# A change to a kernel

A Trainium2 kernel in raw Bass. Each change is traced through the code before it is run; then its result is given, and at the end why.

## The inputs

From the reference program:

~~~python
kernel_name = 'mk_xattn_ffn_d1_seqx_r4_51f25f'
~~~

The reference program's inputs, by name, type and shape:

~~~text
x: float32 [4, 512, 512]
itok_BxS_13_99985: int32 [4, 512]
ctx_2048: float32 [4, 512, 512]
L0_ffn_router_w: float32 [8, 512]
L0_ffn_wg: float32 [8, 512, 512]
L0_ffn_wu: float32 [8, 512, 512]
L0_ffn_wd: float32 [8, 512, 512]
~~~

## The kernel

This version passes the check below. Parts that the changes do not touch are left out, as marked.

~~~python
from contextlib import ExitStack
import concourse.bass as bass
from concourse import mybir
ALU = mybir.AluOpType
ACT = mybir.ActivationFunctionType
X = mybir.AxisListType.X
F32 = mybir.dt.float32
F32R = mybir.dt.float32r
BF16 = mybir.dt.bfloat16
F16 = mybir.dt.float16
I8 = mybir.dt.int8
I16 = mybir.dt.int16
I32 = mybir.dt.int32
U32 = mybir.dt.uint32
P = 128
N = 2048
D = 512
K = D // P
TILES = N // P
E1, E2 = 4, 8
B1 = TILES + E1 - 1
B2 = TILES + E2 - 1
MATS = 3 * E2
# ... lines 24 to 28 left out
SCRATCH_ROWS = FILLER_BLOCK + P
# ... lines 30 to 33 left out
EARLY, EARLY_AFTER = 5, 14
# ... lines 35 to 40 stand in the diff
GROUPS = [range(0, 3), range(3, EARLY), range(EARLY, FULL), range(9, 11), range(11, 15), range(15, 19), range(19, B2)]
EXTRA = (21, 22)
ORDER = [m for m in range(MATS) if m not in EXTRA]
ABOVE = 2
# ... lines 45 to 52 left out
EXTRA_TOTAL = {FIRST_PIECE[i] + SUM_PIECES: i for i in range(2)}
# ... lines 54 to 60 stand in the diff
            return stack[-1].enter_context(nc.sbuf_tensor(name, shape, dt))
# ... lines 62 to 68 stand in the diff
        x = [tile[:, :] for tile in x]
        hT_hi = sb("hT_hi", [P, D], F32R)
        p = sb("p", [P, D], F32)
# ... lines 72 to 78 stand in the diff
        before = sb("before", [P, P], F32)
# ... lines 80 to 95 left out
        earlier = sb("earlier", [P, E1 * TILES], F32)
        placed = sb("placed", [P, E1 * TILES], F32)
        place = sb("place", [P, TILES], F32)
# ... lines 99 to 107 left out
        router = sb("router", [P, K * E2], F32)
# ... lines 109 to 114 left out
        w_scale = sb("w_scale", [P, MATS], F32)
        stats = sb("stats", [P, 6], F32)
        moments = [sb(f"moments{i}", [P, 2], F32) for i in range(2)]
        var_eps = [sb(f"var_eps{i}", [P, 1], F32) for i in range(2)]
# ... lines 119 to 124 stand in the diff
        index_f = [sb(f"index_f{i}", [P, 1], F32) for i in range(2)]
        store_at = [sb(f"store_at{i}", [P, 1], I32) for i in range(ROWS)]
# ... lines 127 to 154 left out
        with ExitStack() as inner:
# ... lines 156 to 163 stand in the diff
        relu, relu2 = sb("relu", [P, D], F32), sb("relu2", [P, D], F32)
# ... lines 165 to 168 left out
        def spare(matrix, n, dt):
            first = matrix * K * D
            return ternary[:, first:first + n].bitcast(dt)
        row_hot = spare(12, TILES * P, F16).rearrange("p (t r) -> p t r", t=TILES)
        block_hot = spare(13, TILES * B1, F16).rearrange("p (t b) -> p t b", t=TILES)
# ... lines 174 to 179 stand in the diff
        def staged_of(i):
            return staged_early[i - 2] if i in (2, 3) else staged[i % 2][:, :]
        assert EXTRA[1] == MATS - 2
        extra = ctx_raw[E1 - 1]
        def cols_of(slots, col, n=1):
            if slots[0] < EARLY:
                tile, first = staged[slots[0] // 3], slots[0] % 3
            else:
                tile, first = late_rows, slots[0] - EARLY
            if len(slots) == 1:
                return tile[:, first * ROW + col:first * ROW + col + n]
# ... lines 191 to 197 stand in the diff
        rT_ps, d_ps = bank[7][:, 0:D // 4].bitcast(BF16), [bank[5], bank[6]]
        last_ps = [rT_ps[:, 0:P], tT_ps[:, 0:P]]
        router_ps = bank[4][:, 0:E2]
# ... lines 201 to 211 left out
        ctx_hi_ready, ctx_lo_ready = sem("ctx_hi_ready"), sem("ctx_lo_ready")
        router_sum_ready, router_mean_ready, centred = (
# ... lines 214 to 216 left out
        blocks_hot_ready, pool_hi_ready = sem("blocks_hot_ready"), sem("pool_hi_ready")
# ... lines 218 to 223 left out
        dve_part, act_part, cut_ready = sem("dve_part"), sem("act_part"), sem("cut_ready")
# ... lines 225 to 227 left out
        x_in_sem = [sem(f"x_in{i}") for i in range(RING)]
        stats_ready, moments_ready, var_ready, rstd1_ready = (
            sem(n) for n in ("stats_ready", "moments_ready", "var_ready", "rstd1_ready"))
        h_ready, hT_ready, hT_hi_ready, hT_lo_ready = (sem(n) for n in ("h_ready", "hT_ready", "hT_hi_ready", "hT_lo_ready"))
        a_ready, sil_ready, p_ready = (sem(n) for n in ("a_ready", "sil_ready", "p_ready"))
        pT_ready, pT_hi_ready, pT_lo_ready = (sem(n) for n in ("pT_ready", "pT_hi_ready", "pT_lo_ready"))
# ... lines 234 to 239 stand in the diff
        row_out = [sem(f"row_out{i}") for i in range(ROWS)]
        filler_out, masked_ready, late_token_ready = (sem(n) for n in ("filler_out", "masked_ready", "late_token_ready"))
        slots_ready, experts2_ready, blocks_ready = (sem(n) for n in ("slots_ready", "experts2_ready", "blocks_ready"))
        spread_ready, by_slot_ready = sem("spread_ready"), sem("by_slot_ready")
        x1_in = [sem(f"x1_in{s}") for s in range(B2)]
        first_sizes, sizes = sem("first_sizes"), sem("sizes")
# ... lines 246 to 256 left out
        def sizes_of(group):
            early = group_of(EARLY) - 1
# ... lines 259 to 263 left out
        def _(sp):
            sp.dma_start(token_ids[:, :], tokens_in).then_inc(token_in, 16)
            sp.dma_start(router[:, :], router_in).then_inc(router_landed, 16)
            def load_context(e):
                sp.dma_start(ctx_raw[e], ctx_in[e]).then_inc(ctx_in_sem[e], 16)
            def load_weights(i):
                if i in (2, 3):
                    sp.dma_start(staged_of(i), weights_in[ORDER[i]]).then_inc(staged_early_in[i - 2], 16)
# ... lines 272 to 278 stand in the diff
            load_weights(0)
            load_context(1)
            load_weights(1)
            sp.wait_ge(gathering, 2)
            load_context(2)
# ... lines 284 to 291 stand in the diff
                if i == 12:
                    heads = x1_rows[0:FILLER_BLOCK].rearrange("(e c) w -> c e w", c=CAP)
                    sp.dma_start(heads[0:P], filler[:, None, :].to_broadcast([P, E2, ROW])).then_inc(filler_out, 16)
                if i == FIRST_PIECE[0] + ABOVE + 1:
                    sp.wait_ge(ctx_lo_ready, E1)
# ... lines 297 to 300 left out
            def load(s):
                first = sp.value_load(base[s >= EARLY][s:s + 1, 0:1], min_val=0, max_val=SCRATCH_ROWS - P)
                sp.dma_start(cols_of([s], 0, ROW), x1_rows[bass.ds(first, P)]).then_inc(x1_in[s], 16)
            sp.wait_ge(slots_ready, 1)
            for b in range(EARLY_AFTER - ROWS + 1, EARLY_AFTER + 1):
# ... lines 306 to 312 stand in the diff
            for b in range(B1 - ROWS, B1):
                sp.wait_ge(row_out[b % ROWS], landed(b))
            sp.wait_ge(y_ready, B1)
            sp.wait_ge(filler_out, 32)
# ... lines 317 to 319 left out
        def _(pool):
# ... lines 321 to 357 left out
            def gather(b):
# ... lines 359 to 362 left out
                if b >= RING:
                    pool.wait_ge(x1_ready, b - RING + 1)
                pool.indirect_dma_start(x[b % RING], None, x_in,
                                        bass.IndirectOffsetOnAxis(ap=gather1[:, b:b + 1], axis=0),
                                        bounds_check=last_token, oob_is_err=False).then_inc(x_in_sem[b % RING], 16)
# ... lines 368 to 374 stand in the diff
                if b >= 2:
                    pool.wait_ge(p_ready, b - 1)
# ... lines 377 to 424 left out
            def place(b):
                if not 0 <= b < B1:
                    return
                if b >= ROWS:
                    pool.wait_ge(row_out[b % ROWS], landed(b - ROWS))
                pool.wait_ge(index_ready, b + 1)
                pool.tensor_scalar(store_at[b % ROWS][:, :], index_f[b % 2][:, :], pad1[:, b:b + 1], None, ALU.add)\
                    .then_inc(store_at_ready, 1)
            def store(b):
                if not 0 <= b < B1:
                    return
                pool.wait_ge(store_at_ready, b + 1)
                pool.wait_ge(norm2, norm2_at(b + 1))
                pool.indirect_dma_start(x1_rows, bass.IndirectOffsetOnAxis(ap=store_at[b % ROWS][:, :], axis=0),
                                        row[b % ROWS][:, :], None, bounds_check=last_place, oob_is_err=False)\
                    .then_inc(row_out[b % ROWS], 16)
# ... lines 441 to 454 left out
            pool.wait_ge(tables1_ready, 1)
# ... lines 456 to 465 stand in the diff
                slots = list(GROUPS[group])
                few = slice(slots[0], slots[-1] + 1)
                late = slots[0] >= EARLY
                first, n = (EARLY, B2 - EARLY) if late else (0, EARLY)
# ... lines 470 to 505 left out
            def scatter(b):
# ... lines 507 to 512 left out
                pool.indirect_dma_start(out, bass.IndirectOffsetOnAxis(ap=token, axis=0),
                                        cols_of([b], 0, D), None, bounds_check=last_token, oob_is_err=False)\
# ... lines 515 to 530 stand in the diff
# ... lines 531 to 541 left out
        def _(act):
# ... lines 543 to 549 stand in the diff
                    return
# ... lines 551 to 556 stand in the diff
# ... lines 557 to 559 left out
# ... lines 560 to 569 stand in the diff
# ... lines 570 to 575 left out
# ... lines 576 to 581 stand in the diff
                    act.wait_ge(extra_part, SCALE_PIECES * x + j)
                nc.scalar.activation(ternary[:, m * K * D + first:m * K * D + end].bitcast(I16),
                                     extra[:, first:end], ACT.Copy, scale=w_scale[:, m:m + 1])\
# ... lines 585 to 599 left out
            def silu(b):
                if not 0 <= b < B1:
                    return
                act.wait_ge(a_ready, b + 1)
# ... lines 604 to 618 stand in the diff
                act.wait_ge(hT_ready, b + 1)
                if b >= 1:
                    act.wait_ge(a_ready, b)
                nc.scalar.activation(hT_hi[:, :], hT_ps[:, :], ACT.Copy).then_inc(hT_hi_ready, 1)
# ... lines 623 to 691 left out
            for t in range(2, TICKS):
                evict_pT(t - 1)
                if t == 2:
# ... lines 695 to 702 stand in the diff
                    scale_part(t + ABOVE)
                if t in EXTRA_SCALES:
                    scale_piece(*EXTRA_SCALES[t])
                if t != B1 - 1:
                    sum_abs(min(t, B1 - 1) + 1 + ABOVE)
                if t in EXTRA_SUMS:
# ... lines 709 to 715 stand in the diff
# ... lines 716 to 741 left out
        def _(dve):
# ... lines 743 to 791 left out
            for first, end in HOT_TILES:
                wide = [P, end - first, P]
# ... lines 794 to 803 left out
            wide = [P, B1, E1 - 1]
# ... lines 805 to 819 left out
            dve.tensor_scalar(ebase16[:, :], iota[:, 0:E2], float(CAP // P), 1.0, ALU.mult,
                              ALU.add).then_inc(consts_ready, 1)
            router3 = router[:, :].rearrange("p (k e) -> p k e", k=K)
            dve.wait_ge(router_mean_ready, 1)
            link(dve.tensor_scalar(router_sum[:, :], router_ps, 1.0 / D, None, ALU.mult))
# ... lines 825 to 838 stand in the diff
                dve.tensor_scalar(w_mean[:, m:m + 1], mean_ps[:, 64 + 2 * i:65 + 2 * i], 1.0 / (D * D), EPS,
                                  ALU.mult, ALU.max).then_inc(w_mean_ready, 1)
            def scale_of(i):
                m = ORDER[i]
# ... lines 843 to 848 stand in the diff
                                  staged_of(i)[:, 0:DVE_COLS], w_scale[:, m:m + 1], None, ALU.mult)\
                    .then_inc(dve_part, 1)
            def limit(m):
                cols = slice(m * K * D, (m + 1) * K * D)
# ... lines 853 to 859 stand in the diff
                dve.wait_ge(extra_abs_ready, SUM_PIECES * (x + 1))
                dve.tensor_reduce(abs_sum[:, 2 * i + 1:2 * i + 2], extra_sum[:, SUM_PIECES * x:SUM_PIECES * (x + 1)],
                                  X, ALU.add).then_inc(extra_total_ready, 1)
# ... lines 863 to 897 left out
            def hT_rest(b):
# ... lines 899 to 901 left out
                dve.tensor_tensor(hT_lo[:, :], hT_ps[:, :], hT_hi[:, :].bitcast(F32), ALU.subtract)\
                    .then_inc(hT_lo_ready, 1)
            def gate(b):
# ... lines 905 to 911 stand in the diff
                    return
                dve.wait_ge(pT_hi_ready, b + 1)
                if b >= 1:
                    dve.wait_ge(y_ready, b)
                dve.tensor_tensor(pT_lo[:, :], pT_ps[:, :], pT_hi[:, :].bitcast(F32), ALU.subtract)\
                    .then_inc(pT_lo_ready, 1)
            def residual(b):
                if not 0 <= b < B1:
                    return
                dve.wait_ge(y_ready, b + 1)
                if b >= 2:
# ... lines 923 to 929 stand in the diff
                    return
                dve.wait_ge(x1_ready, b + 1)
                dve.tensor_scalar(row[b % ROWS][:, NEG:NEG + 1], ln2[b % 2][:, 0:1], -1.0 / D, None, ALU.mult)\
                    .then_inc(mean2_ready, 1)
            def largest(b):
                if not 0 <= b < B1:
                    return
# ... lines 937 to 952 stand in the diff
                dve.wait_ge(choice_ready, b + 1)
                if b >= 2:
                    dve.wait_ge(counted, b - 1)
                dve.tensor_scalar(onehot[b % 2][:, :], iota[:, 0:E2], best_at[:, 0:1], valid[:, b:b + 1],
                                  ALU.is_equal, ALU.mult).then_inc(onehot_ready, 1)
            def row_index(b):
                if not 0 <= b < B1:
                    return
                dve.wait_ge(ranked, b + 1)
                if b >= 2:
                    dve.wait_ge(store_at_ready, b - 1)
                dve.scalar_tensor_tensor(picked_rank[:, :], counts_ps, 1.0, onehot[b % 2][:, :], ALU.mult,
                                         ALU.mult, accum_out=index_f[b % 2][:, :]).then_inc(index_ready, 1)
# ... lines 966 to 1072 left out
            def quantise(b):
                if not 0 <= b < B2:
                    return
                dve.wait_ge(x1_in[b], 16)
                if b >= 2:
                    dve.wait_ge(tT_ready, b - 1)
                else:
                    dve.wait_ge(hT_ready, B1)
                dve.tensor_scalar(t8[b % 2][:, :], cols_of([b], 0, D), cols_of([b], NEG), cols_of([b], SCALE),
                                  ALU.add, ALU.mult).then_inc(t8_ready, 1)
# ... lines 1083 to 1173 left out
            aggregate(3)
# ... lines 1175 to 1194 stand in the diff
                    low_half(3, 0)
                next(interlude, None)
                largest(t - 2)
# ... lines 1198 to 1205 stand in the diff
                        extra_mean(EXTRA_MEAN[t], t + ABOVE)
                    scale_of(t + ABOVE)
                    if t in EXTRA_MEAN:
                        extra_scale(EXTRA_MEAN[t])
# ... lines 1210 to 1216 stand in the diff
                moments_of(t + 2)
                next(interlude, None)
# ... lines 1219 to 1228 left out
                if 2 < t != B1 - 1:
                    cut(t + ABOVE - 1)
# ... lines 1231 to 1259 stand in the diff
            product_scale(0)
            quantise(3)
# ... lines 1262 to 1294 left out
        def _(pe):
# ... lines 1296 to 1304 left out
            def table_part(first, end):
                for t in range(first, end):
                    last = pe.matmul(bank[6][:, 0:B1], row_hot[:, t, :], block_hot[:, t, :],
                                     start=(t == 0), stop=(t == TILES - 1))
                return last
            for i, (first, end) in enumerate(HOT_TILES):
                pe.wait_ge(hot_ready, i + 1)
                last = table_part(first, end)
# ... lines 1313 to 1318 left out
            def transpose1(ps, src):
# ... lines 1320 to 1326 stand in the diff
                        pe.wait_ge(ctx_lo_ready, 1)
                    if n == 1 and b == 1:
                        pe.wait_ge(ctx_lo_ready, e + 1)
                    if n == 2 and b in (0, 1):
                        pe.wait_ge(hT_lo_ready, b + 1)
# ... lines 1332 to 1341 stand in the diff
                    expert_of[b] = pe.value_load(expert1[0:1, b:b + 1], min_val=0, max_val=E1 - 1)
# ... lines 1343 to 1359 left out
            def first_product(b):
                if not 0 <= b < B1:
                    return
                if b < 2:
                    pe.wait_ge(hT_hi_ready, b + 1)
                    pe.wait_ge(ctx_hi_ready, b + 1)
                    pe.wait_ge(centred, 1)
                else:
                    pe.wait_ge(hT_lo_ready, b + 1)
                    pe.wait_ge(p_ready, b - 1)
                if 2 <= b < E1:
# ... lines 1371 to 1377 stand in the diff
                pe.wait_ge(p_ready, b + 1)
# ... lines 1379 to 1381 left out
            def second_product(b):
                if not 0 <= b < B1:
                    return
                ahead = None
                if b < B1 - 1:
                    pe.wait_ge(pT_lo_ready, b + 1)
                if b == B1 - 2:
                    def ahead():
                        transpose_p(B1 - 1)
                if b == B1 - 1:
                    pe.wait_ge(pT_hi_ready, B1)
                    def ahead():
# ... lines 1394 to 1413 stand in the diff
                last.then_inc(logits_ready, 1)
            def rank(b):
                if not 0 <= b < B1:
                    return
                pe.wait_ge(onehot_ready, b + 1)
                if b > EARLY_AFTER:
                    pe.wait_ge(counts_read, 1)
                pe.matmul(counts_ps, before16[:, :], onehot[b % 2][:, :], start=False, stop=True,
                          skip_group_check=True).then_inc(ranked, 1)
            def count_in(b):
                if not 0 <= b < B1:
                    return
                pe.wait_ge(index_ready, b + 1)
                pe.matmul(counts_ps, from16[:, :], onehot[b % 2][:, :], start=False, stop=True,
                          skip_group_check=True).then_inc(counted, 1)
            def transpose2(ps, src):
                for c in range(K // 2):
                    last = pe.transpose(ps[:, c * P:(c + 1) * P],
                                        src[:, 2 * c * P:2 * (c + 1) * P].bitcast(BF16), ident16[:, :])
                return last
            def product2(ps, left, e, kind, ahead=None):
                for k in range(K):
                    if k == K // 2 and ahead is not None:
                        ahead()
                    last = pe.matmul(ps[:, :], side(left[:, :], k),
# ... lines 1439 to 1479 left out
            def up_product(b):
# ... lines 1481 to 1483 left out
                    pe.wait_ge(prod_ready, b - 1)
# ... lines 1485 to 1491 stand in the diff
                    return
# ... lines 1493 to 1506 left out
            def down_product(b):
                if not 0 <= b < B2:
                    return
# ... lines 1510 to 1516 stand in the diff
# ... lines 1517 to 1519 left out
                ahead = None
                if b == B2 - 1:
                    def ahead():
# ... lines 1523 to 1544 left out
            for t in range(2, B1):
                transpose_p(t - 1)
                first_product(t)
# ... lines 1548 to 1581 stand in the diff
# ... lines 1582 to 1612 left out
def kernel(x, itok_BxS_13_99985, ctx_2048, L0_ffn_router_w, L0_ffn_wg, L0_ffn_wu, L0_ffn_wd):
# ... lines 1614 to 1616 left out
    def chunked(w):
        n = w.shape[0]
        w = w.transpose(0, 2, 1).reshape(n, K, P, w.shape[1])
        return np.ascontiguousarray(w.transpose(0, 2, 1, 3).reshape(n, P, -1))
    def paired(w):
# ... lines 1622 to 1632 stand in the diff
    nc = bacc.Bacc("TRN2", target_bir_lowering=False, num_devices=1, dynamic_dma_scratch_size=4096)
    args = [nc.dram_tensor(name, a.shape, mybir.dt.from_np(a.dtype), kind="ExternalInput").ap()
# ... lines 1635 to 1639 left out
~~~

## The check

Each version is built for the chip and then run in the instruction-level simulator with its race detector on. The run must end, and the outputs must be finite and agree with the reference within bounds. A version can fail by a data race, a semaphore race, a deadlock, NaN or inf, wrong values, a read of memory that it has not written, or a refusal by the build. The simulator fills memory that was never written with NaN and refuses most reads of bytes that still belong to an earlier tile.

## Change 1, to the kernel above

~~~diff
--- before.py
+++ after.py
@@ -35,6 +35,11 @@
 FULL = 9
 RUNS = 2 * E2 + 1
 DVE_COLS = 512
+FOLD = 5
+LEFT, RIGHT = E2, E2 + D
+WIDTH = D + 2 * E2
+CR_TICK = FOLD - 1
+SOLO = FOLD + 2 + 2
 RING, ROWS = 5, 3
 WARM_UP = (9, 3)
 TICKS, STEPS = B1 + 1, B2 + 5
@@ -54,7 +59,7 @@
 EXTRA_MEAN = {FIRST_PIECE[i] + SUM_PIECES + 1: i for i in range(2)}
 EXTRA_SCALES = {FIRST_PIECE[i] + SUM_PIECES + 1 + j: (i, j) for i in range(2) for j in range(SCALE_PIECES)}
 EXTRA_CUT = {FIRST_PIECE[i] + SUM_PIECES + 1 + SCALE_PIECES: i for i in range(2)}
-def moe_program(nc, x_in, tokens_in, ctx_in, router_in, weights_in, out):
+def moe_program(nc, x_in, tokens_in, ctx_in, ctx_rows_in, router_in, weights_in, out):
     with ExitStack() as whole:
         stack = [whole]
         def sb(name, shape, dt):
@@ -62,7 +67,8 @@
         def sem(name):
             return whole.enter_context(nc.semaphore(name))
         x1_rows = nc.dram_tensor("x1_rows", [SCRATCH_ROWS, ROW], F32).ap()
-        bank = [whole.enter_context(nc.psum_tensor(f"bank{i}", [P, D], F32)) for i in range(8)]
+        banks = whole.enter_context(nc.psum_tensor("banks", [P, 8 * D], F32))
+        bank = [banks[:, i * D:(i + 1) * D] for i in range(8)]
         ternary = sb("ternary", [P, MATS * K * D], BF16)
         staged = [sb(f"staged{i}", [P, K * D], F32) for i in range(2)]
         x = [sb(f"x{i}", [P, D], F32) for i in range(RING - 1)]
@@ -72,7 +78,6 @@
         pT_hi, pT_lo = sb("pT_hi", [P, D], F32R), sb("pT_lo", [P, D], F32R)
         row = [sb(f"row{i}", [P, ROW], F32) for i in range(ROWS)]
         squares = sb("squares", [P, D], F32)
-        x1T = sb("x1T", [P, D], F32)
         filler = sb("filler", [P, ROW], F32)
         ident = sb("ident", [P, P], F32)
         ident16 = sb("ident16", [P, P], BF16)
@@ -119,6 +124,8 @@
         rstd1 = [sb(f"rstd1_{i}", [P, 1], F32) for i in range(2)]
         ln2 = [sb(f"ln2_{i}", [P, 5], F32) for i in range(2)]
         best = sb("best", [P, 8], F32)
+        own_logits = [sb(f"own_logits{i}", [P, E2], F32) for i in range(2)]
+        summed = sb("summed", [P, E2], F32)
         best_at = sb("best_at", [P, 8], U32)
         onehot = [sb(f"onehot{i}", [P, E2], BF16) for i in range(2)]
         picked_rank = sb("picked_rank", [P, E2], F32)
@@ -156,8 +163,8 @@
             stack.append(inner)
             h = sb("h", [P, D], F32)
             hT_lo = sb("hT_lo", [P, D], F32R)
-            ctx_hi = sb("ctx_hi", [P, E1 * K * D], F32R)
-            ctx_lo = sb("ctx_lo", [P, E1 * K * D], F32R)
+            ctx_hi = sb("ctx_hi", [P, E1 * K * WIDTH], F32R)
+            ctx_lo = sb("ctx_lo", [P, E1 * K * WIDTH], F32R)
             stack.pop()
         t8 = [sb(f"t8_{i}", [P, D], I8) for i in range(2)]
         qT = [sb(f"qT{i}", [P, D], BF16) for i in range(2)]
@@ -174,6 +181,14 @@
         ones_wide = spare(14, 2 * E1 * TILES, F32)
         ctx_raw = [spare(16 + 2 * e, 2 * K * D, F32) for e in range(E1)]
         assert ORDER[-1] % 3 == 2
+        ctx_rows = [spare(m, 2 * K * D, F32) for m in (12, 14, 16, 20)]
+        early_home = spare(18, 2 * K * D // 2, F32)
+        x1T, router_pad = early_home[:, 0:D], early_home[:, D:D + P]
+        crT = early_home[:, D + P:D + 3 * P]
+        def whole_chunks(halves, e):
+            return halves[:, :].rearrange("p (e k w) -> p e k w", e=E1, k=K)[:, e, :, LEFT:RIGHT]
+        def beside(halves, first):
+            return halves[:, :].rearrange("p (e k w) -> p e k w", e=E1, k=K)[:, :, :, first:first + E2]
         staged_early = [spare(8, 2 * K * D, F32), spare(10, 2 * K * D, F32)]
         x.append(spare(X_MATRIX, 2 * D, F32))
         assert ORDER[X_MATRIX] == X_MATRIX and (B1 - 1) % RING < RING - 1 and X_USERS[-1] + 2 < X_MATRIX - ABOVE
@@ -191,7 +206,14 @@
             three = tile[:, first * ROW:(first + len(slots)) * ROW].rearrange("p (s c) -> p s c", c=ROW)
             return three[:, :, col:col + n]
         hT_ps, pT_ps, x1T_ps, y_ps = bank[0], bank[1], bank[2], bank[3]
-        a_ps = [bank[4], bank[5]]
+        cr_ps = bank[7][:, P:3 * P]
+        own_ps, carried_ps = bank[4][:, D // 2 - E2:D // 2], bank[3][:, D // 2:D // 2 + E2]
+        def a_ps(b):
+            return bank[4 + b % 2] if b < FOLD else banks[:, 4 * D + D // 2:5 * D + D // 2]
+        def y_of(b):
+            return y_ps if b < FOLD else banks[:, 2 * D + D // 2:3 * D + D // 2]
+        def chosen(t):
+            return [b for b in (t - 3,) if b < FOLD] + [b for b in (t - 2,) if b >= FOLD]
         counts_ps, mean_ps, logits_ps = bank[6][:, 0:E2], bank[6], bank[7]
         tT_ps = bank[0][:, 0:D // 4].bitcast(BF16)
         g_ps, u_ps = [bank[4], bank[3]], [bank[1], bank[2]]
@@ -234,6 +256,10 @@
         y_ready, x1_ready, mean2_ready, norm2 = (sem(n) for n in ("y_ready", "x1_ready", "mean2_ready", "norm2"))
         squares_ready, largest_ready = sem("squares_ready"), sem("largest_ready")
         x1T_ready, x1T_copied, logits_ready = (sem(n) for n in ("x1T_ready", "x1T_copied", "logits_ready"))
+        ctx_rows_in_sem = [sem(f"ctx_rows_in{e}") for e in range(E1)]
+        pad_ready, cr_ready, cr_copied, crT_ready, cr_halves_ready = (
+            sem(n) for n in ("pad_ready", "cr_ready", "cr_copied", "crT_ready", "cr_halves_ready"))
+        sides_ready, kept_ready, summed_ready = (sem(n) for n in ("sides_ready", "kept_ready", "summed_ready"))
         best_ready, choice_ready, onehot_ready = sem("best_ready"), sem("choice_ready"), sem("onehot_ready")
         ranked, index_ready, counted, counts_read = (sem(n) for n in ("ranked", "index_ready", "counted", "counts_read"))
         store_at_ready = sem("store_at_ready")
@@ -272,7 +298,7 @@
                     return
                 if i >= 4:
                     last = i - 4 if i < 6 else i - 2
-                    sp.wait_ge(dve_part, last + 1)
+                    sp.wait_ge(dve_part, min(last + 1, SOLO))
                     sp.wait_ge(act_part, last + 1)
                 sp.dma_start(staged_of(i), weights_in[ORDER[i]]).then_inc(staged_in[i % 2], 16)
             load_context(0)
@@ -284,8 +310,17 @@
             load_weights(2)
             load_weights(3)
             load_context(3)
+            def load_rows(e):
+                sp.wait_ge(ctx_lo_ready, (0, 0, 1, E1 - 1)[e]) if e > 1 else None
+                sp.dma_start(ctx_rows[e], ctx_rows_in[e]).then_inc(ctx_rows_in_sem[e], 16)
             for i in range(4, len(ORDER)):
                 load_weights(i)
+                if i == 5:
+                    load_rows(0)
+                    load_rows(1)
+                if i == 6:
+                    load_rows(2)
+                    load_rows(3)
                 if i == 5:
                     sp.wait_ge(made, 12)
                     sp.dma_start(x1_rows[FILLER_BLOCK:SCRATCH_ROWS], filler[:, :]).then_inc(filler_out, 16)
@@ -306,7 +341,6 @@
                 sp.wait_ge(row_out[b % ROWS], landed(b))
             for s in range(EARLY):
                 if s % 3 == 0:
-                    sp.wait_ge(dve_part, len(ORDER) - 1 + s // 3)
                     sp.wait_ge(act_part, len(ORDER) - 1 + s // 3)
                 load(s)
             sp.wait_ge(slots_ready, 2)
@@ -368,7 +402,15 @@
             def high_halves(e):
                 pool.wait_ge(ctx_lo_ready, e)
                 pool.wait_ge(ctx_in_sem[e], 16)
-                pool.tensor_copy(ctx_hi[:, e * K * D:(e + 1) * K * D], ctx_raw[e]).then_inc(pool_hi_ready, 1)
+                pool.tensor_copy(whole_chunks(ctx_hi, e), ctx_raw[e].rearrange("p (k d) -> p k d", k=K))\
+                    .then_inc(pool_hi_ready, 1)
+            def pad_router():
+                three = router_pad.rearrange("p (k e) -> p k e", k=K)
+                pool.wait_ge(ctx_lo_ready, 2)
+                pool.memset(router_pad, 0.0).then_inc(pad_ready, 1)
+                pool.wait_ge(centred, 1)
+                pool.wait_ge(pad_ready, 1)
+                pool.tensor_copy(three[:, :, 0:E2], router[:, :].rearrange("p (k e) -> p k e", k=K)).then_inc(pad_ready, 1)
             def inverse_deviation(b):
                 if not 0 <= b < B1:
                     return
@@ -456,10 +498,15 @@
             for t in range(TICKS):
                 if t >= 2:
                     gather(t + 3)
+                if t == 3:
+                    pad_router()
+                if t == FOLD + 3:
+                    place(FOLD)
+                    store(FOLD)
                 if t < B1:
                     quantising(t - 2)
-                    place(t - 3)
-                    store(t - 3)
+                    place(chosen(t)[0])
+                    store(chosen(t)[0])
                 if t >= 2:
                     inverse_deviation(t + 2)
             def factors_of(group):
@@ -515,16 +562,14 @@
                     .then_inc(out_done, 16)
             deviation_of(B1 - 2)
             roots_of(B1 - 2)
-            place(B1 - 3)
             scale_of(B1 - 2)
             ratio_of(B1 - 2)
-            store(B1 - 3)
+            place(B1 - 2)
+            store(B1 - 2)
             deviation_of(B1 - 1)
-            place(B1 - 2)
+            place(B1 - 1)
             roots_of(B1 - 1)
-            store(B1 - 2)
             scale_of(B1 - 1)
-            place(B1 - 1)
             ratio_of(B1 - 1)
             store(B1 - 1)
             for u in range(STEPS):
@@ -543,7 +588,7 @@
             act.preload_act_table(ACT.Silu)
             def high_halves(e):
                 act.wait_ge(ctx_in_sem[e], 16)
-                nc.scalar.activation(ctx_hi[:, e * K * D:(e + 1) * K * D], ctx_raw[e], ACT.Copy)\
+                nc.scalar.activation(whole_chunks(ctx_hi, e), ctx_raw[e].rearrange("p (k d) -> p k d", k=K), ACT.Copy)\
                     .then_inc(ctx_hi_ready, 1)
             def sum_abs(i):
                 if i >= len(ORDER):
@@ -551,6 +596,10 @@
                 m = ORDER[i]
                 if m == X_MATRIX:
                     act.wait_ge(x1_ready, X_USERS[-1] + 1)
+                if m == 12:
+                    act.wait_ge(crT_ready, E1 // 2)
+                if m == 18:
+                    act.wait_ge(logits_ready, FOLD)
                 if m > EXTRA[1]:
                     act.wait_ge(extra_part, SCALE_PIECES * len(EXTRA))
                 if i in (2, 3):
@@ -560,10 +609,10 @@
                 nc.scalar.activation(ternary[:, m * K * D:(m + 1) * K * D], staged_of(i), ACT.Abs,
                                      accum_out=abs_sum[:, 2 * i:2 * i + 1]).then_inc(abs_ready, 1)
             def scale_part(i):
-                m = ORDER[i]
+                m, first = ORDER[i], DVE_COLS if i < SOLO else 0
                 act.wait_ge(w_scale_ready, i + 1)
-                nc.scalar.activation(ternary[:, m * K * D + DVE_COLS:(m + 1) * K * D].bitcast(I16),
-                                     staged_of(i)[:, DVE_COLS:], ACT.Copy, scale=w_scale[:, m:m + 1])\
+                nc.scalar.activation(ternary[:, m * K * D + first:(m + 1) * K * D].bitcast(I16),
+                                     staged_of(i)[:, first:], ACT.Copy, scale=w_scale[:, m:m + 1])\
                     .then_inc(act_part, 1)
             def sum_piece(x, j):
                 n = K * D // SUM_PIECES
@@ -576,6 +625,8 @@
             def scale_piece(x, j):
                 m, first, end = EXTRA[x], EXTRA_CUTS[j], EXTRA_CUTS[j + 1]
                 act.wait_ge(extra_scale_ready, x + 1)
+                if x == 0 and j == 0:
+                    act.wait_ge(crT_ready, E1 // 2)
                 if j == 0:
                     act.wait_ge(extra_abs_ready, SUM_PIECES * (x + 1))
                 else:
@@ -604,15 +655,21 @@
                 act.wait_ge(rstd1_ready, b + 1)
                 if b >= 1:
                     act.wait_ge(pT_ready, b)
-                nc.scalar.activation(p[:, :], a_ps[b % 2][:, :], ACT.Silu, scale=rstd1[b % 2][:, :])\
-                    .then_inc(sil_ready, 1)
+                nc.scalar.activation(p[:, :], a_ps(b), ACT.Silu, scale=rstd1[b % 2][:, :]).then_inc(sil_ready, 1)
             def evict_x1T(b):
-                if not 0 <= b < B1:
+                if not 0 <= b < FOLD:
                     return
                 act.wait_ge(x1T_ready, b + 1)
                 if b >= 1:
                     act.wait_ge(logits_ready, b)
-                nc.scalar.activation(x1T[:, :], x1T_ps[:, :], ACT.Copy).then_inc(x1T_copied, 1)
+                else:
+                    act.wait_ge(ctx_lo_ready, 2)
+                nc.scalar.activation(x1T, x1T_ps[:, :], ACT.Copy).then_inc(x1T_copied, 1)
+            def copy_cr(pair):
+                act.wait_ge(cr_ready, pair + 1)
+                if pair >= 1:
+                    act.wait_ge(crT_ready, pair)
+                nc.scalar.activation(crT, cr_ps, ACT.Copy).then_inc(cr_copied, 1)
             def evict_hT(b):
                 if not 0 <= b < B1:
                     return
@@ -695,8 +752,12 @@
                     sum_abs(2 + ABOVE)
                 square(t - 2)
                 silu(t)
+                if t == CR_TICK:
+                    copy_cr(0)
                 evict_x1T(t - 2)
                 evict_hT(t + 1)
+                if t == CR_TICK + 1:
+                    copy_cr(1)
                 if t == 2:
                     scale_part(3)
                 if t < B1:
@@ -709,7 +770,6 @@
                     sum_piece(*EXTRA_SUMS[t])
             evict_tT(0)
             square(B1 - 1)
-            evict_x1T(B1 - 1)
             scale_part(B1 + ABOVE)
             evict_tT(1)
             copy_by_slot(0)
@@ -825,14 +885,44 @@
             dve.tensor_tensor(router3, router3, router_sum[:, None, :].to_broadcast([P, K, E2]),
                               ALU.subtract).then_inc(centred, 1)
             def low_half(e, part):
-                first = part * K * D // 2
-                cols = slice(e * K * D + first, e * K * D + first + K * D // 2)
+                two = slice(part * K // 2, (part + 1) * K // 2)
                 if part == 0:
                     dve.wait_ge(*((ctx_hi_ready, e + 1) if e < 2 else (pool_hi_ready, e - 1)))
-                ins = dve.tensor_tensor(ctx_lo[:, cols], ctx_raw[e][:, first:first + K * D // 2],
-                                        ctx_hi[:, cols].bitcast(F32), ALU.subtract)
+                ins = dve.tensor_tensor(whole_chunks(ctx_lo, e)[:, two],
+                                        ctx_raw[e].rearrange("p (k d) -> p k d", k=K)[:, two],
+                                        whole_chunks(ctx_hi, e)[:, two].bitcast(F32), ALU.subtract)
                 if part == 1:
                     ins.then_inc(ctx_lo_ready, 1)
+            def sides_of_router():
+                wide = [P, E1, K, E2]
+                chunks = router[:, :].rearrange("p (k e) -> p k e", k=K)[:, None, :, :].to_broadcast(wide)
+                dve.tensor_copy(beside(ctx_hi, 0), chunks).then_inc(sides_ready, 1)
+                dve.wait_ge(sides_ready, 1)
+                dve.tensor_tensor(beside(ctx_lo, 0), chunks, beside(ctx_hi, 0).bitcast(F32), ALU.subtract)\
+                    .then_inc(sides_ready, 1)
+            def cr_halves(pair):
+                two = slice(2 * pair, 2 * pair + 2)
+                made_of = cr_ps.rearrange("p (e k w) -> p e k w", e=2, k=K)[:, :, :, 0:E2]
+                high, low = (beside(halves, RIGHT)[:, two] for halves in (ctx_hi, ctx_lo))
+                dve.wait_ge(crT_ready, pair + 1)
+                dve.tensor_copy(high, made_of).then_inc(cr_halves_ready, 1)
+                dve.wait_ge(cr_halves_ready, 2 * pair + 1)
+                dve.tensor_tensor(low, made_of, high.bitcast(F32), ALU.subtract).then_inc(cr_halves_ready, 1)
+            def keep_logits(b):
+                if not FOLD <= b < B1:
+                    return
+                dve.wait_ge(sil_ready, b + 1)
+                if b >= FOLD + 2:
+                    dve.wait_ge(summed_ready, b - FOLD - 1)
+                dve.tensor_copy(own_logits[b % 2][:, :], own_ps).then_inc(kept_ready, 1)
+            def sum_logits(b):
+                if not FOLD <= b < B1:
+                    return
+                dve.wait_ge(y_ready, b + 1)
+                dve.wait_ge(kept_ready, b - FOLD + 1)
+                if b > FOLD:
+                    dve.wait_ge(choice_ready, b)
+                dve.tensor_tensor(summed[:, :], carried_ps, own_logits[b % 2][:, :], ALU.add).then_inc(summed_ready, 1)
             def mean_of(i):
                 m = ORDER[i]
                 dve.wait_ge(mean_ready, i + 1)
@@ -843,6 +933,8 @@
                 dve.wait_ge(w_mean_ready, i + 1)
                 dve.reciprocal(w_scale[:, m:m + 1], w_mean[:, m:m + 1]).then_inc(w_scale_ready, 1)
             def scale_part(i):
+                if i >= SOLO:
+                    return
                 m = ORDER[i]
                 dve.wait_ge(w_scale_ready, i + 1)
                 dve.tensor_scalar(ternary[:, m * K * D:m * K * D + DVE_COLS].bitcast(I16),
@@ -853,7 +945,8 @@
                 dve.tensor_scalar(ternary[:, cols], ternary[:, cols].bitcast(I16), 1.0, -1.0, ALU.min, ALU.max)\
                     .then_inc(cut_ready, 1)
             def cut(i):
-                dve.wait_ge(dve_part, i + 1)
+                if i < SOLO:
+                    dve.wait_ge(dve_part, i + 1)
                 dve.wait_ge(act_part, i + 1)
                 limit(ORDER[i])
             def extra_total(x, i):
@@ -905,7 +998,7 @@
                 if not 0 <= b < B1:
                     return
                 dve.wait_ge(sil_ready, b + 1)
-                dve.scalar_tensor_tensor(p[:, :], a_ps[b % 2][:, :], rstd1[b % 2][:, :], p[:, :],
+                dve.scalar_tensor_tensor(p[:, :], a_ps(b), rstd1[b % 2][:, :], p[:, :],
                                          ALU.mult, ALU.mult).then_inc(p_ready, 1)
             def pT_rest(b):
                 if not 0 <= b < B1:
@@ -923,7 +1016,7 @@
                     dve.wait_ge(norm2, norm2_at(b - 1))
                 if b >= ROWS:
                     dve.wait_ge(row_out[b % ROWS], landed(b - ROWS))
-                dve.scalar_tensor_tensor(row[b % ROWS][:, 0:D], y_ps[:, :], 1.0, x[b % RING], ALU.mult,
+                dve.scalar_tensor_tensor(row[b % ROWS][:, 0:D], y_of(b), 1.0, x[b % RING], ALU.mult,
                                          ALU.add, accum_out=ln2[b % 2][:, 0:1]).then_inc(x1_ready, 1)
             def negative_mean(b):
                 if not 0 <= b < B1:
@@ -937,16 +1030,21 @@
                 dve.wait_ge(squares_ready, b + 1)
                 dve.tensor_scalar(squares[:, :], squares[:, :], 0.0, 1e-37, ALU.max, ALU.max,
                                   accum_out=ln2[b % 2][:, 3:4]).then_inc(largest_ready, 1)
+            def logits_of(b):
+                return logits_ps[:, 0:E2] if b < FOLD else summed[:, :]
             def top_logits(b):
                 if not 0 <= b < B1:
                     return
-                dve.wait_ge(logits_ready, b + 1)
-                dve.max(best[:, :], logits_ps[:, 0:E2]).then_inc(best_ready, 1)
+                if b < FOLD:
+                    dve.wait_ge(logits_ready, b + 1)
+                else:
+                    dve.wait_ge(summed_ready, b - FOLD + 1)
+                dve.max(best[:, :], logits_of(b)).then_inc(best_ready, 1)
             def choice(b):
                 if not 0 <= b < B1:
                     return
                 dve.wait_ge(best_ready, b + 1)
-                dve.max_index(best_at[:, :], best[:, :], logits_ps[:, 0:E2]).then_inc(choice_ready, 1)
+                dve.max_index(best_at[:, :], best[:, :], logits_of(b)).then_inc(choice_ready, 1)
             def one_hot(b):
                 if not 0 <= b < B1:
                     return
@@ -1175,20 +1273,31 @@
             variance(3)
             early, factors = early_slots(), mean_products()
             for t in range(2, TICKS):
-                interlude = early if t == EARLY_AFTER + 4 else iter(())
+                interlude = early if t == EARLY_AFTER + 3 else iter(())
+                first, *second = chosen(t)
+                sum_logits(t - 2)
                 residual(t - 2)
-                top_logits(t - 3)
+                if t == FOLD + 3:
+                    row_index(FOLD)
+                top_logits(first)
                 negative_mean(t - 2)
                 next(interlude, None)
-                choice(t - 3)
+                choice(first)
                 next(interlude, None)
-                one_hot(t - 3)
+                one_hot(first)
                 next(interlude, None)
+                for b in second:
+                    top_logits(b)
                 normalise(t + 1)
+                for b in second:
+                    choice(b)
+                    one_hot(b)
                 if t == 3:
                     low_half(3, 1)
                 next(interlude, None)
                 pT_rest(t - 1)
+                if t in (CR_TICK + 1, CR_TICK + 2):
+                    cr_halves(t - CR_TICK - 1)
                 if t == 2:
                     mean_of(3)
                     scale_of(3)
@@ -1198,8 +1307,11 @@
                 next(interlude, None)
                 if t == 2:
                     scale_part(3)
+                if t == 3:
+                    sides_of_router()
                 next(interlude, None)
                 gate(t)
+                keep_logits(t)
                 if t < B1:
                     mean_of(t + ABOVE)
                     if t in EXTRA_MEAN:
@@ -1210,7 +1322,7 @@
                     scale_part(t + ABOVE)
                 next(interlude, None)
                 if t < B1:
-                    row_index(t - 3)
+                    row_index(first)
                 next(interlude, None)
                 hT_rest(t + 1)
                 next(interlude, None)
@@ -1231,29 +1343,22 @@
                 if t == B1 - 2:
                     cut(t + ABOVE)
             quantise(0)
-            row_index(B1 - 3)
+            row_index(B1 - 2)
+            sum_logits(B1 - 1)
             residual(B1 - 1)
+            top_logits(B1 - 1)
             negative_mean(B1 - 1)
-            quantise(1)
+            choice(B1 - 1)
             mean_of(B1 + ABOVE)
             scale_of(B1 + ABOVE)
-            next(factors)
-            top_logits(B1 - 2)
-            next(factors)
-            choice(B1 - 2)
-            next(factors)
-            one_hot(B1 - 2)
+            one_hot(B1 - 1)
+            quantise(1)
             for _ in factors:
                 pass
+            row_index(B1 - 1)
             largest(B1 - 1)
-            row_index(B1 - 2)
-            scale_part(B1 + ABOVE)
-            top_logits(B1 - 1)
-            choice(B1 - 1)
-            one_hot(B1 - 1)
             quantise(2)
             cut(B1 + ABOVE)
-            row_index(B1 - 1)
             product_of(0)
             first_factors()
             largest_product(0)
@@ -1320,7 +1425,7 @@
                 for k in range(K):
                     last = pe.transpose(ps[:, k * P:(k + 1) * P], src[:, k * P:(k + 1) * P], ident[:, :])
                 return last
-            def product1(ps, hi, lo, e, b=None, ahead=None):
+            def product1(pieces, hi, lo, e, b=None, ahead=None):
                 pairs = [(hi, ctx_hi), (hi, ctx_lo), (lo, ctx_hi)]
                 for n, (left, right) in enumerate(pairs):
                     if n == 1 and b == 0:
@@ -1332,10 +1437,39 @@
                     if n == 2 and ahead is not None:
                         ahead()
                     for k in range(K):
-                        last = pe.matmul(ps[:, :], left[:, k * P:(k + 1) * P],
-                                         right[:, bass.ds(e * (K * D) + k * D, D)],
-                                         start=(n == 0 and k == 0), stop=(n == 2 and k == K - 1))
+                        for ps, first, columns in pieces:
+                            last = pe.matmul(ps, left[:, k * P:(k + 1) * P],
+                                             right[:, bass.ds(e * (K * WIDTH) + k * WIDTH + first, columns)],
+                                             start=(n == 0 and k == 0), stop=(n == 2 and k == K - 1))
                 return last
+            def columns_of(b, second):
+                half = D // 2
+                if b < FOLD:
+                    return [(y_ps[:, :] if second else bank[4 + b % 2][:, :], LEFT, D)]
+                if second:
+                    return [(bank[2][:, half:], LEFT, half), (bank[3][:, 0:half + E2], LEFT + half, half + E2)]
+                return [(bank[4][:, half - E2:], 0, half + E2), (bank[5][:, 0:half], LEFT + half, half)]
+            def cr_products(pair):
+                pe.wait_ge(pad_ready, 2)
+                if pair == 0:
+                    pe.wait_ge(choice_ready, CR_TICK - 2)
+                else:
+                    pe.wait_ge(cr_halves_ready, 2 * pair)
+                for i in range(2):
+                    pe.wait_ge(ctx_rows_in_sem[2 * pair + i], 16)
+                    for k in range(K):
+                        for g in range(K):
+                            last = pe.matmul(cr_ps[g * 32:(g + 1) * 32, i * P:(i + 1) * P],
+                                             router_pad[:, k * 32:(k + 1) * 32],
+                                             ctx_rows[2 * pair + i][:, k * D + g * P:k * D + (g + 1) * P],
+                                             start=(k == 0), stop=(k == K - 1))
+                last.then_inc(cr_ready, 1)
+            def cr_transposes(pair):
+                pe.wait_ge(cr_copied, pair + 1)
+                pe.wait_ge(choice_ready, CR_TICK + pair - 1)
+                for i in range(2):
+                    last = pe.transpose(cr_ps[:, i * P:(i + 1) * P], crT[:, i * P:(i + 1) * P], ident[:, :])
+                last.then_inc(crT_ready, 1)
             expert_of = {}
             def load_expert(b):
                 if 0 <= b < B1:
@@ -1371,7 +1505,13 @@
                     pe.wait_ge(ctx_lo_ready, expert_of[b] + 1)
                 if b == E1:
                     pe.wait_ge(ctx_lo_ready, E1)
-                product1(a_ps[b % 2], hT_hi, hT_lo, expert_of[b], b).then_inc(a_ready, 1)
+                if b >= FOLD:
+                    pe.wait_ge(p_ready, b)
+                if b > FOLD:
+                    pe.wait_ge(kept_ready, b - FOLD)
+                if b == FOLD:
+                    pe.wait_ge(sides_ready, 2)
+                product1(columns_of(b, False), hT_hi, hT_lo, expert_of[b], b).then_inc(a_ready, 1)
             def transpose_p(b):
                 if not 0 <= b < B1:
                     return
@@ -1394,20 +1534,27 @@
                         pe.wait_ge(pT_lo_ready, B1)
                 if b >= 1:
                     pe.wait_ge(x1_ready, b)
-                product1(y_ps, pT_hi, pT_lo, expert_of[b], ahead=ahead).then_inc(y_ready, 1)
+                if b == FOLD:
+                    pe.wait_ge(x1T_copied, FOLD)
+                    pe.wait_ge(cr_halves_ready, E1)
+                product1(columns_of(b, True), pT_hi, pT_lo, expert_of[b], ahead=ahead).then_inc(y_ready, 1)
             def transpose_x1(b):
-                if not 0 <= b < B1:
+                if not 0 <= b < FOLD:
                     return
                 pe.wait_ge(x1_ready, b + 1)
                 if b >= 1:
                     pe.wait_ge(x1T_copied, b)
                 transpose1(x1T_ps, row[b % ROWS]).then_inc(x1T_ready, 1)
             def logits(b):
-                if not 0 <= b < B1:
+                if not 0 <= b < FOLD:
                     return
                 pe.wait_ge(x1T_copied, b + 1)
                 if b >= 1:
                     pe.wait_ge(choice_ready, b)
+                if b + 2 >= CR_TICK:
+                    pe.wait_ge(cr_copied, min(b + 3 - CR_TICK, E1 // 2))
+                if b + 2 > CR_TICK:
+                    pe.wait_ge(cr_halves_ready, 2 * (b + 2 - CR_TICK))
                 for k in range(K):
                     last = pe.matmul(logits_ps[:, 0:E2], x1T[:, k * P:(k + 1) * P],
                                      router[:, k * E2:(k + 1) * E2], start=(k == 0), stop=(k == K - 1))
@@ -1485,7 +1632,7 @@
                 if b == 0:
                     pe.wait_ge(pT_lo_ready, B1)
                 if b == 1:
-                    pe.wait_ge(x1T_copied, B1)
+                    pe.wait_ge(x1_ready, B1)
                 product2(u_ps[b % 2], qT[b % 2], ffn_expert[b], 1).then_inc(u_ready, 1)
             def transpose_r(b):
                 if not 0 <= b < B2:
@@ -1510,7 +1657,7 @@
                 pe.wait_ge(rT_ready, b + 1)
                 if b == 0:
                     pe.wait_ge(cut_ready, MATS)
-                    pe.wait_ge(p_ready, B1 - 1)
+                    pe.wait_ge(p_ready, B1)
                 elif b == B2 - 2:
                     pe.wait_ge(prod_ready, B2 - 1)
                 elif b == B2 - 1:
@@ -1548,34 +1695,38 @@
                 load_expert(t + 1)
                 if t == 2:
                     sum_mean(3)
-                rank(t - 3)
+                if t == CR_TICK:
+                    cr_products(0)
+                if t in (CR_TICK + 1, CR_TICK + 2):
+                    cr_transposes(t - CR_TICK - 1)
+                if t == FOLD + 3:
+                    count_in(FOLD)
+                rank(chosen(t)[0])
                 transpose_x1(t - 2)
                 transpose_h(t + 1)
                 sum_mean(t + ABOVE)
+                if t == CR_TICK + 1:
+                    cr_products(1)
                 second_product(t - 1)
                 logits(t - 2)
-                count_in(t - 3)
-            transpose_x1(B1 - 2)
+                count_in(chosen(t)[0])
+                if t == FOLD + 2:
+                    rank(FOLD)
             second_product(B1 - 1)
-            rank(B1 - 3)
-            logits(B1 - 2)
-            count_in(B1 - 3)
+            rank(B1 - 2)
+            count_in(B1 - 2)
             transpose_q(0)
             load_ffn_expert(0)
-            transpose_x1(B1 - 1)
             sum_mean(B1 + ABOVE)
+            rank(B1 - 1)
             gate_product(0)
-            logits(B1 - 1)
-            rank(B1 - 2)
             transpose_q(1)
             spread_means(0)
-            count_in(B1 - 2)
             up_product(0)
             load_ffn_expert(1)
-            rank(B1 - 1)
+            count_in(B1 - 1)
             gate_product(1)
             transpose_q(2)
-            count_in(B1 - 1)
             up_product(1)
             load_ffn_expert(2)
             gate_product(2)
@@ -1622,11 +1773,16 @@
         n = w.shape[0]
         w = w.transpose(0, 2, 1).reshape(n, K // 2, P, 2, w.shape[1])
         return np.ascontiguousarray(w.transpose(0, 2, 1, 3, 4).reshape(n, P, -1))
+    def by_rows(w):
+        n = w.shape[0]
+        w = w.reshape(n, K, P, w.shape[2]).transpose(0, 2, 1, 3)
+        return np.ascontiguousarray(w.reshape(n, P, -1))
     wg, wu, wd = (np.asarray(w) for w in (L0_ffn_wg, L0_ffn_wu, L0_ffn_wd))
     arrays = {
         "x_rows": np.ascontiguousarray(np.asarray(x).reshape(N, D)),
         "token_ids_in": np.ascontiguousarray(np.asarray(itok_BxS_13_99985).reshape(TILES, P).T),
         "ctx_chunks": chunked(np.asarray(ctx_2048)),
+        "ctx_rows": by_rows(np.asarray(ctx_2048)),
         "router_chunks": chunked(np.asarray(L0_ffn_router_w)[None])[0],
         "weight_chunks": paired(np.stack([wg, wu, wd], axis=1).reshape(MATS, D, D)),
     }
~~~

### Trace

1. Hunks, in order.
- Constants: FOLD=5, LEFT=8, RIGHT=520, WIDTH=528, CR_TICK=4, SOLO=9.
- A new input `ctx_rows_in`; the banks become slices of one PSUM tensor `banks`; `x1T` leaves its own SBUF tensor.
- New `own_logits`, `summed`; `ctx_hi`/`ctx_lo` widened; new homes inside `ternary` (12, 14, 16, 20, and 18).
- New views `a_ps(b)`, `y_of(b)`, `cr_ps`, `own_ps`, `carried_ps`, and the list `chosen(t)`; twelve semaphores.
- SP: row loads and capped `dve_part` waits. Pool: `pad_router` and shifted place/store.
- ACT: guards on 12, 18 and 21, whole-matrix scaling from i=9, `copy_cr`.
- DVE: sides, halves, kept and summed logits, a reordered tail. PE: split products, cr products and transposes, reordered rank/count. Host: `by_rows`.

2. Mathematics. `chunked` gives chunk k row p, column o = w[o, kP+p]; `by_rows` gives w[kP+p, j]. `cr_products` computes, for quadrant g, sum over o of router[o,e]·w[o, gP+j], which is (ctx·router) transposed. After the transpose, column g*32+e holds it, and `made_of` takes `0:E2` of each 32. It goes into RIGHT. First product b≥5: columns 0..263 into bank 4 columns 248..511 (own logits at 248..255), then 264..519 into bank 5 columns 0..255. Second: 8..263 to bank 2 columns 256..511, 264..527 to bank 3 columns 0..263. The views agree: `own_ps` 248:256, `carried_ps` 256:264. The scale `rstd1` is applied only in silu/gate, and the router is centred, so own plus carried is the logit of x1.

3. Written bits. Each piece has its own bank and its own `start` at k=0. In `cr_products` four groups are open at once, in four different quadrants of bank 7; the Trainium skill's PSUM page says a starting matmul clears bits per bank and per 32-partition quadrant, so they are independent. i=1 starts after i=0 has finished. Every output starts at a multiple of 32.

4. Does another engine read bank 7 while PE writes it? t=4: `cr_products(0)` waits `choice_ready` 2, and logits issued so far are b=0,1. `logits(2)` waits `cr_copied` 1. t=5: `cr_transposes(0)` waits `choice_ready` 3; `cr_products(1)` waits `cr_halves_ready` 2; `logits(3)` waits `cr_copied` 2. t=6: `cr_transposes(1)` waits `choice_ready` 4; `logits(4)` waits `cr_halves_ready` 4. Every pair is ordered.

5. Can that stall? t=5: PE runs transpose_p(4), first_product(5), cr_transposes(0), transpose_x1(3), transpose_h(6), cr_products(1). DVE reaches choice(2) from y_ready 4 and logits_ready 3, both PE t=4; then pT_rest(4), cr_halves(0). ACT: silu(5), evict_x1T(3), evict_hT(6), copy_cr(1). All producers stand earlier. t=6: second_product(5) waits x1T_copied 5, whose transpose_x1(4) precedes it, and cr_halves_ready 4, after cr_transposes(1). No cycle.

6. Banks 4 and 5 lose their alternation. Could first_product(b) overwrite live data? `pe.wait_ge(p_ready, b)` covers gate(b-1), and `kept_ready, b - FOLD` covers keep_logits(b-1); b=5 needs only gate(4). Banks 2 and 3: second_product(b) waits `x1_ready, b`; sum_logits(b-1) is an earlier DVE instruction than that residual, on a strict FIFO engine.

7. In the tail, keep_logits(18) reads bank 4 after p_ready 19, and gate_product(0) writes it. PE now issues rank(18) first, which waits onehot_ready 19, later on DVE than keep_logits(18) and residual(18). `down_product(0)` now waits `p_ready, B1`, for bank 5.

8. `chosen`: t=4 gives [1]; t=7 [4,5]; t=8 [6]; t=18 [16]; t=19 [17]. Rank/count: t=7 rank(4), count_in(4), rank(5); t=8 count_in(5), rank(6), count_in(6). DVE row_index(4) at t=7, row_index(5) early and 6 late at t=8. one_hot(6) waits counted 5, at PE t=7. Pool place/store(5) at t=8, then quantising(6), place(6). Tail: row_index(17), one_hot(18), row_index(18) match rank(17), count_in(17), rank(18), count_in(18). The early interlude moves to t=17, where first is 15, as it was at 18; rank(15) still waits `counts_read`, and count_in(14) is at t=16.

9. Buffers. `summed`: sum_logits(b) waits choice_ready b. `own_logits`: keep(7) waits summed_ready 1. `ctx_rows[2]` over ctx_raw[0] waits ctx_lo_ready 1, `ctx_rows[3]` over ctx_raw[2] waits 3. `ctx_rows[0]` and `[1]` cover the table tiles at 12 to 14, with load_weights(5)'s dve_part 2 and act_part 2 before them; the printed chain reaches those through PE means issued after the tables, though the middle lines are left out. The home in 18: evict_x1T(0) and pad_router wait ctx_lo_ready 2, and copy_cr follows evict_x1T(0) on ACT. It is reclaimed by `m == 18` waiting logits_ready 5; matrices 12 to 17 and 20 by `m == 12` waiting crT_ready 2. Matrix 21 is guarded in scale_piece; where sum_piece writes is not shown. X_MATRIX is not shown; 14+2 < X-2 leaves 19 or 20 under the printed assert, and only 20 would clash with ctx_rows[3].

10. Never-written reads? LEFT is filled at t=3 and first_product(5) waits sides_ready 2; RIGHT is filled by t=6 and second_product(5) waits cr_halves_ready 4. router_pad is zeroed, then filled, behind pad_ready 2. crT rows come from all four quadrants. Those columns do not overlap the ctx columns PE reads meanwhile.

11. Semaphore totals: dve_part ends at 9, and SP waits min(last+1, 9). The early loads dropped their dve_part wait, but staged matrices 20 and 21 are read only by ACT; act_part 21 and 22 cover that. cut skips dve_part at i≥9.

12. Operands: sum_logits has one PSUM input; GpSimd touches SBUF only; AP depth is partition plus three. Space: 2 KiB added to the ctx halves, 2 KiB returned by x1T, 96 bytes new.

13. No printed line fails. The riskiest access is PE's rewrite of bank 4 at each b≥6, closed by `pe.wait_ge(kept_ready, b - FOLD)`. The residual risk lies in the unseen X_MATRIX, sum_piece and factor lines. The forecast is a pass.

Verdict before the run: it passes the check (chance of passing: 75 in 100).

### Result

The version passed the check. It also gave the right result on a Trainium2 chip.

## Why change 1 passed

A near version failed with a data race:

~~~text
PsumBankConflict: PSUM bank conflict (core 0): DVE READ(banks) and the earlier Activation READ(banks) both use PSUM bank 4, partitions 0-31, and nothing orders them: the earlier instruction is Activation instruction #44 and engine DVE is only synchronized with Activation instructions through #43.
Prior Instruction I-1310 : ACT Activation wait:S[pT_ready]>=5 out=[dt.float32@p_set:[[512, 128], [1, 512]]] in=[dt.float32@banks_set+2304:[[4096, 128], [1, 512]], 0, dt.float32@rstd1_1_set:[[1, 128], [1, 1]], 0] func=ActivationFunctionType.Silu  update:S[sil_ready]++1
[cut]
~~~

From that version to this one (the hunks that bear on the fault; 2 others are left out):

~~~diff
--- before.py
+++ after.py
@@ -912,13 +912,13 @@
                 if not FOLD <= b < B1:
                     return
-                dve.wait_ge(a_ready, b + 1)
+                dve.wait_ge(sil_ready, b + 1)
                 if b >= FOLD + 2:
                     dve.wait_ge(summed_ready, b - FOLD - 1)
-                dve.tensor_copy(own_logits[b % 2][:, :], own_ps)
+                dve.tensor_copy(own_logits[b % 2][:, :], own_ps).then_inc(kept_ready, 1)
             def sum_logits(b):
                 if not FOLD <= b < B1:
                     return
                 dve.wait_ge(y_ready, b + 1)
-                dve.wait_ge(p_ready, b + 1)
+                dve.wait_ge(kept_ready, b - FOLD + 1)
                 if b > FOLD:
                     dve.wait_ge(choice_ready, b)
@@ -1311,6 +1311,6 @@
                     sides_of_router()
                 next(interlude, None)
+                gate(t)
                 keep_logits(t)
-                gate(t)
                 if t < B1:
                     mean_of(t + ABOVE)
@@ -1508,4 +1508,6 @@
                 if b >= FOLD:
                     pe.wait_ge(p_ready, b)
+                if b > FOLD:
+                    pe.wait_ge(kept_ready, b - FOLD)
                 if b == FOLD:
                     pe.wait_ge(sides_ready, 2)
~~~

The easiest place to break is `keep_logits`. For block 5 onward, `own_ps` is columns 248 to 255 of bank 4. The Silu of the same block reads `a_ps(b)`, which starts at column 256 of bank 4 and runs into bank 5. The columns are disjoint, yet the Trainium skill's PSUM page says that two engines in one bank and quadrant at once collide, reads against reads included.

This version's copy waits `dve.wait_ge(sil_ready, b + 1)`, so Silu(b) has finished. It also stands after `gate(t)`, which waits for the same count.

For block 5 the near version had only `dve.wait_ge(a_ready, b + 1)` and put the copy ahead of `gate(t)`. Its message names a DVE read and the earlier Activation read of bank 4. That Activation is the Silu waiting `S[pT_ready]>=5`, which is block 5. Its input offset 2304 is 4·512 + 256. DVE was synchronized only through #43, one short of that Silu, #44. The message does not print the DVE instruction; it is likely the `own_ps` copy.

With the copy after `gate`, `p_ready` no longer covers it. `pe.wait_ge(kept_ready, b - FOLD)` holds the next first product, and with it the next Silu, behind the copy.

The trace in hindsight. Steps 6 and 13 decided it: `kept_ready` keeps the PE off bank 4. They cover only PE against DVE. No step tests the copy against Silu, the pair that failed in the near version, so `sil_ready` in `keep_logits` went unnamed.

Step 10 is false in "LEFT is filled at t=3": LEFT is 8, where the context columns begin; `sides_of_router` fills columns 0 to 7. Step 11's "staged matrices 20 and 21" are positions 20 and 21 of `ORDER`, which hold matrices 20 and 23; its `act_part` counts 21 and 22 are right. The other counts hold on recount, among them 12 semaphores, `dve_part` ending at 9 and 96 new bytes.

Step 9 rested on left-out lines for the tables, `X_MATRIX` and `sum_piece`, and step 2 on the left-out normalisation. The pass in the simulator leaves none of these as a failure on the tested inputs, and the chip gave the right result.

To carry over. When a change adds a read of a few columns of a PSUM bank, check every other engine that reads or writes that bank and quadrant, other readers of disjoint columns included, and find the wait on that engine's completion.
